# A change to a kernel

A Trainium2 kernel in raw Bass. Each change is traced through the code before it is run; then its result is given, and at the end why.

## The inputs

From the reference program:

~~~python
kernel_name = 'mk_early_fusion_embed_d2_tok_img768_r4_28ceae'
~~~

The reference program's inputs, by name, type and shape:

~~~text
x: float32 [32, 3, 96, 96]
x_txt: int32 [32, 128]
mask_BS_i2_0: int32 [32, 128]
L0_tok_W_repr: float32 [5, 3]
L0_tok_b_repr: float32 [5]
L0_tok_W_proj: float32 [5, 192, 256]
L0_tok_b_proj: float32 [5, 192]
L0_txt_token_table: float32 [8000, 192]
L0_txt_segm_table: float32 [3, 192]
L0_attn_Wqkv: float32 [576, 192]
L0_attn_Wproj: float32 [192, 192]
L0_attn_Wv: float32 [16, 256]
L0_attn_bv: float32 [16]
L0_ffn_gate_weight: float32 [8, 192]
L0_ffn_w1: float32 [8, 192, 768]
L0_ffn_b1: float32 [8, 768]
L0_ffn_w2: float32 [8, 768, 192]
L0_ffn_b2: float32 [8, 192]
L1_attn_Wq: float32 [192, 192]
L1_attn_bq: float32 [192]
L1_attn_Wk: float32 [192, 192]
L1_attn_bk: float32 [192]
L1_attn_Wv: float32 [192, 192]
L1_attn_bv: float32 [192]
L1_attn_Wo: float32 [192, 192]
L1_attn_bo: float32 [192]
L1_attn_rel_emb: float32 [65, 16]
L1_ffn_gate_w: float32 [8, 192]
L1_ffn_gate_b: float32 [8]
L1_ffn_W1: float32 [8, 192, 192]
L1_ffn_B1: float32 [8, 192]
L1_ffn_W3: float32 [8, 192, 192]
L1_ffn_B3: float32 [8, 192]
L1_ffn_W2: float32 [8, 96, 192]
L1_ffn_B2: float32 [8, 192]
L1_ffn_Ws1: float32 [192, 192]
L1_ffn_Bs1: float32 [192]
L1_ffn_Ws3: float32 [192, 192]
L1_ffn_Bs3: float32 [192]
L1_ffn_Ws2: float32 [96, 192]
L1_ffn_Bs2: float32 [192]
~~~

## The kernel

This version passes the check below. Parts that the changes do not touch are left out, as marked.

~~~python
from contextlib import ExitStack
import numpy as np
import concourse.bass as bass
from concourse import mybir
F32 = mybir.dt.float32
I32 = mybir.dt.int32
BF16 = mybir.dt.bfloat16
ALU = mybir.AluOpType
ACT = mybir.ActivationFunctionType
AX = mybir.AxisListType.X
B = 32
NI = 36
NT = 128
T = NI + NT
S = B * T
D = 192
G = 2
GF = D // G
# ... lines 19 to 56 left out
def wait_reuse(eng, sem, value):
    if not (isinstance(value, int) and value <= 0):
        eng.wait_ge(sem, value)
# ... lines 60 to 62 left out
def build_attention0(nc, h_in, h_out, c):
    with ExitStack() as ctx:
        def sb(name, shape):
            return ctx.enter_context(nc.sbuf_tensor("a0_" + name, shape, F32))
        def ps(name, shape):
            return ctx.enter_context(nc.psum_tensor("a0_" + name, shape, F32))
        def sem(name):
            return nc.alloc_semaphore(name="a0_" + name)
        ident = sb("ident", [128, 128])
# ... lines 72 to 84 left out
        stats = sb("stats", [TR, 2, 6])
# ... lines 86 to 88 left out
        xn = sb("xn", [TR, 2, D])
        xt = sb("xt", [GF, G, T])
# ... lines 91 to 134 left out
        xn_ready = sem("xn_ready")
        xt_done = sem("xt_done")
        xt_copied = sem("xt_copied")
# ... lines 138 to 149 left out
        logits_done = sem("logits_done")
# ... lines 151 to 154 left out
        turned = sem("turned")
        turned_copied = sem("turned_copied")
# ... lines 157 to 166 left out
        block = ctx.enter_context(nc.Block())
# ... lines 168 to 441 left out
QG = 3
# ... lines 443 to 446 left out
def build_attention1(nc, h_in, h_out, c):
    with ExitStack() as ctx:
        def sb(name, shape):
            return ctx.enter_context(nc.sbuf_tensor("a1_" + name, shape, F32))
        def ps(name, shape):
            return ctx.enter_context(nc.psum_tensor("a1_" + name, shape, F32))
        def sem(name):
            return nc.alloc_semaphore(name="a1_" + name)
        ident = sb("ident", [128, 128])
# ... lines 456 to 469 left out
        stats = sb("stats", [TR, 2, 6])
# ... lines 471 to 473 left out
        xn = sb("xn", [TR, 2, D])
        xt = [sb(f"xt{p}", [GF, G, T]) for p in range(2)]
# ... lines 476 to 501 left out
        stats_ready = sem("stats_ready")
# ... lines 503 to 505 left out
        xn_ready = sem("xn_ready")
        xt_done = sem("xt_done")
        xt_copied = sem("xt_copied")
# ... lines 509 to 518 left out
        turned = sem("turned")
# ... lines 520 to 534 left out
        block = ctx.enter_context(nc.Block())
# ... lines 536 to 668 left out
        def _(act):
# ... lines 670 to 675 left out
            def copy_qk(b, p):
                act.wait_ge(qk_done, b + 1)
                for o in range(2 * G):
                    nc.scalar.activation(qk[p][:, o, 0:T], p_q[0:GF, o // 3, (o % 3) * T:(o % 3 + 1) * T], ACT.Identity,
                                         bias=bqk[:, o:o + 1], scale=SCALE if o < G else 1.0).then_inc(qk_copied, 1)
            def second(b, p, place):
# ... lines 682 to 688 left out
                for k in range(NG3 + 2):
                    if k < NG3:
                        act.wait_ge(ntop_ready, NG3 * b + k + 1)
                        wait_reuse(act, turned, NG3 * b + max(k - 2, 0))
                        for i in range(QG):
                            at = QG * k + i
# ... lines 695 to 707 left out
        def _(pe):
# ... lines 709 to 789 left out
            def project_out(b, p):
                pe.wait_ge(ct_copied, b + 1)
                pe.wait_ge(v_ready, b + 2 if not isinstance(b, int) else min(b + 2, B))
# ... lines 793 to 801 left out
NTILE = S // 128
CH = 4
# ... lines 804 to 806 left out
M0 = H0 // 128
KEPT = 2 * S
E1 = 9
I1 = 96
PC = 256
# ... lines 812 to 815 left out
def in_pairs(eng, step):
    for p in range(2):
        step(p, p)
    with eng.Fori(1, NTILE // 2) as pair:
        for p in range(2):
            step(pair * 2 + p, p)
    step(NTILE - 1, 0)
def over_chunks(eng, step):
    step(0, CH)
    with eng.Fori(1, NCH) as i:
        step(i, CH)
    step(NCH, NTILE - NCH * CH)
@stage
def build_norm(nc, pre, h_in, ident_in, gate_in, t, n_gate):
    with ExitStack() as ctx:
        def sb(name, shape):
            return ctx.enter_context(nc.sbuf_tensor(pre + name, shape, F32))
        def sem(name):
            return nc.alloc_semaphore(name=pre + name)
        h, xt, logits, ident = t["h"], t.get("xt"), t["logits"], t["ident"]
        wg = sb("wg", [GF, G, n_gate])
        stats = sb("stats", [128, NTILE, 6])
        mean = sb("mean", [128, NTILE])
        gap = sb("gap", [128, NTILE])
# ... lines 840 to 845 stand in the diff
        p_x = ctx.enter_context(nc.psum_tensor(pre + "p_x", [128, 2, 512], F32))
        p_l = ctx.enter_context(nc.psum_tensor(pre + "p_l", [128, 512], F32))
        loaded = sem("loaded")
        half_ready = sem("half_ready")
        stats_ready = sem("stats_ready")
# ... lines 851 to 853 left out
        xn_ready = sem("xn_ready")
        xt_done = sem("xt_done")
        xs_copied = sem("xs_copied")
        xt_copied = sem("xt_copied")
        row_copied = sem("row_copied")
        logits_done = sem("logits_done")
        block = ctx.enter_context(nc.Block())
        @block.sync
        def _(sp):
            sp.dma_start(h[:], h_in.rearrange("(t p) f -> p t f", p=128)).then_inc(loaded, 16)
            sp.dma_start(wg[:], gate_in).then_inc(loaded, 16)
            sp.dma_start(ident[:], ident_in).then_inc(loaded, 16)
# ... lines 866 to 880 stand in the diff
            nc.vector.tensor_tensor(var[:], stats[:, :, 2], stats[:, :, 5], ALU.add).then_inc(vec, 1)
            dve.wait_ge(vec, 3)
            nc.vector.tensor_scalar(mean[:], mean[:], 0.5, None, ALU.mult).then_inc(vec, 1)
            nc.vector.scalar_tensor_tensor(sq[:], gap[:], 0.25, gap[:], ALU.mult, ALU.mult).then_inc(vec, 1)
            nc.vector.tensor_scalar(var[:], var[:], 1.0 / D, EPS, ALU.mult, ALU.add).then_inc(vec, 1)
            dve.wait_ge(vec, 6)
# ... lines 887 to 903 stand in the diff
        @block.scalar
# ... lines 905 to 913 stand in the diff
        @block.tensor
# ... lines 915 to 931 stand in the diff
    dve.wait_ge(vec, at + 1)
    nc.vector.tensor_tensor(shifted[:], logits[:], stat[:].unsqueeze(2).broadcast_to(wide), ALU.subtract
# ... lines 934 to 936 left out
    dve.wait_ge(vec, at + 3)
    nc.vector.reciprocal(stat[:], stat[:]).then_inc(vec, 1)
    dve.wait_ge(vec, at + 4)
    nc.vector.tensor_tensor(logits[:], shifted[:], stat[:].unsqueeze(2).broadcast_to(wide), ALU.mult
                            ).then_inc(vec, 1)
    dve.wait_ge(vec, at + 5)
    return at + 5
@stage
def build_gate0(nc, c, t):
    with ExitStack() as ctx:
        def sb(name, shape, dt=F32):
            return ctx.enter_context(nc.sbuf_tensor("g0_" + name, shape, dt))
        def sem(name):
            return nc.alloc_semaphore(name="g0_" + name)
        NB = 30
        logits, gate = t["logits"], t["gate"]
# ... lines 953 to 958 left out
        before = sb("before", [128, E0 * NTILE])
# ... lines 960 to 966 left out
        ones = sb("ones", [128, 128])
# ... lines 968 to 971 left out
        loaded = sem("loaded")
# ... lines 973 to 983 left out
        block = ctx.enter_context(nc.Block())
        @block.sync
        def _(sp):
            for dst, src in ((bits[:], c["bits"]), (bits_f[:], c["bits_f"]), (ones[:], c["ones"]),
                             (lower[:], c["lower"])):
                sp.dma_start(dst, src).then_inc(loaded, 16)
        @block.scalar
        def _(act):
            act.wait_ge(vec, 2)
            nc.scalar.activation(shifted[:], shifted[:], ACT.Exp).then_inc(exp_done, 1)
        @block.vector
        def _(dve):
            dve.wait_ge(loaded, 64)
            at = expert_softmax(nc, dve, vec, 0, exp_done, logits, shifted, stat, E0)
# ... lines 998 to 1036 left out
        def _(pe):
            pe.wait_ge(loaded, 64)
            with pe.Fori(0, NB) as i:
                pe.wait_ge(counted, i + 1)
                nc.tensor.matmul(p_c[:, 0:1], ones[:], count[:], start=True, stop=True).then_inc(summed, 1)
            pe.wait_ge(masks_ready, 2)
            nc.tensor.matmul(p_c[:, 1:2], ones[:], count[:], start=True, stop=True)
            flat = ties[:].rearrange("p e t -> p (e t)")
            nc.tensor.matmul(p_r[:, 0:E0 * NTILE], lower[:], flat, start=True, stop=True)
            nc.tensor.matmul(p_t[:, 0:E0 * NTILE], ones[:], flat, start=True, stop=True).then_inc(ranks_done, 1)
@stage
def build_gate1(nc, c, t):
    with ExitStack() as ctx:
        def sb(name, shape, dt=F32):
            return ctx.enter_context(nc.sbuf_tensor("g1_" + name, shape, dt))
        def sem(name):
            return nc.alloc_semaphore(name="g1_" + name)
        E, GR = E1 - 1, (E1 - 1) // 2
        logits, gate = t["logits"], t["gate"]
        shifted = sb("shifted", [128, NTILE, E])
        stat = sb("stat", [128, NTILE])
        bias = sb("bias", [128, E])
# ... lines 1059 to 1061 left out
        earlier = sb("earlier", [128, E, E])
# ... lines 1063 to 1065 left out
        loaded = sem("loaded")
        vec = sem("vec")
        exp_done = sem("exp_done")
        block = ctx.enter_context(nc.Block())
        @block.sync
        def _(sp):
            sp.dma_start(bias[:], c["gate_b"].broadcast_to([128, E])).then_inc(loaded, 16)
            sp.dma_start(earlier[:], c["earlier"]).then_inc(loaded, 16)
        @block.scalar
        def _(act):
            act.wait_ge(vec, 2)
            nc.scalar.activation(shifted[:], shifted[:], ACT.Exp).then_inc(exp_done, 1)
        @block.vector
        def _(dve):
# ... lines 1080 to 1101 left out
            dve.wait_ge(loaded, 32)
# ... lines 1103 to 1110 left out
            ranks(biased[:], E, rank[:])
            link(nc.vector.tensor_scalar(rank[:], rank[:], 2.0, None, ALU.is_lt))
# ... lines 1113 to 1167 stand in the diff
            return ctx.enter_context(nc.sbuf_tensor(pre + name, shape, dt))
        def sem(name):
            return nc.alloc_semaphore(name=pre + name)
        E, ET = 8, 8 * NTILE
        gate, table, chosen = t["gate"], t["table"], t["chosen"]
# ... lines 1173 to 1177 left out
        ones = sb("ones", [128, 128])
        zeros = sb("zeros", [128, 2, D + 9])
        sel = sb("sel", [128, E, NTILE])
        tot = sb("tot", [128, ET])
        before = sb("before", [128, E, NTILE])
# ... lines 1183 to 1201 left out
        loaded = sem("loaded")
# ... lines 1203 to 1213 left out
        block = ctx.enter_context(nc.Block())
        @block.sync
        def _(sp):
            for dst, src in consts:
                sp.dma_start(dst, src).then_inc(loaded, 16)
            sp.dma_start(rows[0:S, :].rearrange("(t p) f -> p t f", p=128), t["rows"][:]).then_inc(stored, 16)
# ... lines 1220 to 1227 left out
        def _(pool):
            nc.gpsimd.memset(ones[:], 1.0).then_inc(cleared, 1)
            nc.gpsimd.memset(zeros[:], 0.0).then_inc(cleared, 1)
# ... lines 1231 to 1270 left out
            def step(i, p):
                wait_reuse(dve, listed, i - 1)
                for hot, x, n, ready in ((hi_hot, hi, SLOTS, hi_ready), (lo_hot, lo, 128, lo_ready)):
                    nc.vector.tensor_tensor(
                        hot[p][:], iota[:, 0:n].unsqueeze(1).broadcast_to([128, E, n]),
                        x[:, bass.ds(i, 1), :].rearrange("p a e -> p (a e)").unsqueeze(2).broadcast_to([128, E, n]),
                        ALU.is_equal).then_inc(ready, 1)
# ... lines 1278 to 1287 left out
        def _(act):
            act.wait_ge(loaded, 16 * len(consts))
            def step(i, p):
                act.wait_ge(hi_ready, i + 1)
                wait_reuse(act, listed, i - 1)
                nc.scalar.activation(hi_val[p][:, :, 0, :], hi_hot[p][:], ACT.Copy, scale=part[:, 1:2]
                                     ).then_inc(val_ready, 1)
                nc.scalar.activation(hi_val[p][:, :, 1, :], hi_hot[p][:], ACT.Copy, scale=iota[:, bass.ds(i, 1)]
                                     ).then_inc(val_ready, 1)
            in_pairs(act, step)
        @block.tensor
        def _(pe):
            pe.wait_ge(loaded, 16 * len(consts))
# ... lines 1301 to 1304 left out
            nc.tensor.matmul(p_t[:, 0:ET], ones[:], flat, start=True, stop=True).then_inc(counted, 1)
            def step(i, p):
                pe.wait_ge(lo_ready, i + 1)
                pe.wait_ge(val_ready, 2 * i + 2)
                for e in range(E):
                    mm = nc.tensor.matmul(p_s[:, 0:2 * SLOTS], lo_hot[p][:, e, :],
                                          hi_val[p][:, e, :, :].rearrange("p v s -> p (v s)"),
                                          start=(isinstance(i, int) and i == 0 and e == 0),
                                          stop=(isinstance(i, int) and i == NTILE - 1 and e == E - 1))
                mm.then_inc(listed, 1)
            in_pairs(pe, step)
def ahead(i, s, n):
    i, s = i + (s + n) // 4, (s + n) % 4
    return None if isinstance(i, int) and 4 * i + s >= NCHK else (i, s)
# ... lines 1319 to 1326 left out
@stage
def build_sparse0(nc, c, t, rows, h_out):
    with ExitStack() as ctx:
        def sb(name, shape, dt=F32):
            return ctx.enter_context(nc.sbuf_tensor("s0_" + name, shape, dt))
# ... lines 1332 to 1350 stand in the diff
        p_y = ctx.enter_context(nc.psum_tensor("s0_p_y", [128, 2, 512], F32))
        p_xt = p_x[0:GF, 0:G * PC].rearrange("p (g t) -> p g t", g=G)
        one_ready = sem("one_ready")
# ... lines 1354 to 1357 left out
        w2_in = [sem(f"w2_in{s}") for s in range(4)]
        turned = sem("turned")
# ... lines 1360 to 1365 stand in the diff
        y_ready = sem("y_ready")
        scattered = sem("scattered")
        block = ctx.enter_context(nc.Block())
        @block.gpsimd
        def _(pool):
            nc.gpsimd.memset(one[:], 1.0).then_inc(one_ready, 1)
            pool.wait_ge(one_ready, 1)
# ... lines 1373 to 1389 left out
            def step(i, s):
                ch = 4 * i + s
                pool.wait_ge(y_ready, ch + 1)
                wait_reuse(pool, scattered, 32 * ch)
                carry(1, ch)
                for a in range(2):
                    nc.gpsimd.indirect_dma_start(h_out[:, :],
                                                 bass.IndirectOffsetOnAxis(ap=at[s][:, a:a + 1], axis=0),
                                                 y[s][a][:], None, compute_op=ALU.add).then_inc(scattered, 16)
                nxt = ahead(i, s, 3)
                if nxt:
                    gather(*nxt)
# ... lines 1402 to 1406 left out
        def _(dve):
            def indices(i, s):
                wait_reuse(dve, scattered, 32 * (4 * i + s - 3))
                nc.vector.tensor_copy(at[s][:], table[:, bass.ds(4 * i + s, 1), :].rearrange("p a k -> p (a k)")
                                      ).then_inc(at_ready, 1)
            def copy_xt(i, s):
                dve.wait_ge(turned, 4 * i + s + 1)
# ... lines 1414 to 1422 stand in the diff
                                            chosen[:, bass.ds(ch, 1), :].rearrange("p a e -> p (a e)"), ALU.mult
                                            ).then_inc(picked_ready, 1)
                dve.wait_ge(picked_ready, 2 * ch + 2)
                nc.vector.reduce_sum(gate_s[s][:], picked[:], AX).then_inc(gate_ready, 1)
                nxt = ahead(i, s, 1)
                if nxt:
# ... lines 1429 to 1438 stand in the diff
            in_fours(dve, step)
        @block.scalar
        def _(act):
            def step(i, s):
                ch = 4 * i + s
                act.wait_ge(w2_in[s], 16 * i + 16)
                for k in range(M0):
# ... lines 1446 to 1452 stand in the diff
            def turn(i, s):
                pe.wait_ge(x_in[s], 32 * i + 32)
                wait_reuse(pe, xt_copied, 4 * i + s)
# ... lines 1456 to 1459 left out
                mm.then_inc(turned, 1)
            def first(i, s, k):
                ch = 4 * i + s
                if k == 0:
                    pe.wait_ge(xt_copied, ch + 1)
                    pe.wait_ge(w1_in[s], 16 * i + 16)
                wait_reuse(pe, gelu_done, M0 * ch + k - 1)
# ... lines 1467 to 1470 left out
            def second(i, s, k):
                ch = 4 * i + s
                if k == 0:
                    pe.wait_ge(w2_in[s], 16 * i + 16)
                    wait_reuse(pe, y_ready, ch - 1)
                pe.wait_ge(gelu_done, M0 * ch + k + 1)
# ... lines 1477 to 1481 left out
            def step(i, s):
                nxt = ahead(i, s, 1)
                for k in range(M0):
                    if k + 1 < M0:
                        first(i, s, k + 1)
                    elif nxt:
                        first(*nxt, 0)
                    second(i, s, k)
                    if k == 2 and nxt:
                        turn(*nxt)
# ... lines 1492 to 1495 left out
def build_sparse1(nc, c, t, rows, h_out):
    with ExitStack() as ctx:
        def sb(name, shape, dt=F32):
            return ctx.enter_context(nc.sbuf_tensor("s1_" + name, shape, dt))
        def sem(name):
            return nc.alloc_semaphore(name="s1_" + name)
        E = E1 - 1
        W2, B13 = G * 4 * I1, G * 4 * I1 + D
        ALPHA, LIMIT = 1.702, 7.0
        RW = rows.shape[1]
        table, chosen = t["table"], t["chosen"]
# ... lines 1507 to 1513 stand in the diff
        lin = sb("lin", [I1, PC])
# ... lines 1515 to 1521 stand in the diff
        gate_s = [sb(f"gate_s{s}", [128, 2]) for s in range(4)]
        y = [[sb(f"y{s}{a}", [128, D]) for a in range(2)] for s in range(4)]
        p_x = ctx.enter_context(nc.psum_tensor("s1_p_x", [128, 512], F32))
        p_h = ctx.enter_context(nc.psum_tensor("s1_p_h", [128, 2, 4, PC], F32))
        p_y = ctx.enter_context(nc.psum_tensor("s1_p_y", [128, 2, 512], F32))
        p_xt = p_x[0:GF, 0:G * PC].rearrange("p (g t) -> p g t", g=G)
        one_ready = sem("one_ready")
# ... lines 1529 to 1532 left out
        turned = sem("turned")
        xt_copied = sem("xt_copied")
# ... lines 1535 to 1538 left out
        h3_copied = sem("h3_copied")
# ... lines 1540 to 1544 left out
        act_ready = sem("act_ready")
        second_done = sem("second_done")
        y_ready = sem("y_ready")
        scattered = sem("scattered")
        block = ctx.enter_context(nc.Block())
# ... lines 1550 to 1556 stand in the diff
            def gather(i, s):
                ch = 4 * i + s
                pool.wait_ge(at_ready, ch + 1)
                carry(0, ch)
                for a in range(2):
                    nc.gpsimd.indirect_dma_start(x[s][a][:], None, rows[:, :],
# ... lines 1563 to 1569 stand in the diff
                pool.wait_ge(y_ready, ch + 1)
                wait_reuse(pool, scattered, 32 * ch)
                carry(1, ch)
                for a in range(2):
                    nc.gpsimd.indirect_dma_start(h_out[:, :],
                                                 bass.IndirectOffsetOnAxis(ap=at[s][:, a:a + 1], axis=0),
                                                 y[s][a][:], None, compute_op=ALU.add).then_inc(scattered, 16)
                nxt = ahead(i, s, 3)
# ... lines 1578 to 1584 left out
        def _(dve):
            def indices(i, s):
                wait_reuse(dve, scattered, 32 * (4 * i + s - 3))
                nc.vector.tensor_copy(at[s][:], table[:, bass.ds(4 * i + s, 1), :].rearrange("p a k -> p (a k)")
                                      ).then_inc(at_ready, 1)
            def swiglu(i, s):
                ch = 4 * i + s
                dve.wait_ge(w_in[s], 16 * i + 16)
# ... lines 1593 to 1599 stand in the diff
                nc.vector.tensor_scalar(xg[:], prod[:, 0, :], LIMIT, None, ALU.min).then_inc(xg_ready, 1)
                nc.vector.tensor_scalar(xl[:], prod[:, 1, :], -LIMIT, LIMIT, ALU.max, ALU.min).then_inc(xl_ready, 1)
                dve.wait_ge(xg_ready, ch + 1)
                dve.wait_ge(xl_ready, ch + 1)
                nc.vector.scalar_tensor_tensor(lin[:], xl[:], 1.0, xg[:], ALU.add, ALU.mult).then_inc(lin_ready, 1)
# ... lines 1605 to 1616 stand in the diff
                                            chosen[:, bass.ds(ch, 1), :].rearrange("p a e -> p (a e)"), ALU.mult
                                            ).then_inc(picked_ready, 1)
                dve.wait_ge(picked_ready, 2 * ch + 2)
                nc.vector.reduce_sum(gate_s[s][:], picked[:], AX).then_inc(gate_ready, 1)
                nxt = ahead(i, s, 1)
                if nxt:
                    swiglu(*nxt)
                dve.wait_ge(gate_ready, ch + 1)
                dve.wait_ge(second_done, ch + 1)
                for a in range(2):
# ... lines 1627 to 1632 stand in the diff
            in_fours(dve, step)
        @block.scalar
        def _(act):
            def copy_xt(i, s):
                act.wait_ge(turned, 4 * i + s + 1)
                nc.scalar.copy(xt[s % 2][:], p_xt).then_inc(xt_copied, 1)
            def step(i, s):
                ch = 4 * i + s
                act.wait_ge(w_in[s], 16 * i + 16)
                act.wait_ge(h3_done, ch + 1)
# ... lines 1643 to 1649 stand in the diff
                act.wait_ge(xg_ready, ch + 1)
                wait_reuse(act, act_ready, ch)
                nc.scalar.activation(sg[:], xg[:], ACT.Sigmoid, scale=ALPHA).then_inc(sg_ready, 1)
# ... lines 1653 to 1655 left out
        def _(pe):
            def turn(i, s):
                pe.wait_ge(x_in[s], 32 * i + 32)
                wait_reuse(pe, xt_copied, 4 * i + s)
# ... lines 1660 to 1663 left out
                mm.then_inc(turned, 1)
            def first(i, s):
                ch = 4 * i + s
                pe.wait_ge(xt_copied, ch + 1)
                pe.wait_ge(w_in[s], 16 * i + 16)
                for half, done in ((2, h3_done), (0, h1_done)):
                    if half == 2:
                        wait_reuse(pe, h3_copied, 2 * (ch - 1))
                    else:
# ... lines 1673 to 1679 stand in the diff
            def second(i, s):
                ch = 4 * i + s
                wait_reuse(pe, y_ready, ch - 1)
                pe.wait_ge(act_ready, ch + 1)
                for a in range(2):
                    mm = nc.tensor.matmul(p_y[:, s % 2, a * D:(a + 1) * D], act_t[s % 2][:, a * 128:(a + 1) * 128],
                                          w[s][:, W2:W2 + D], start=True, stop=True)
                mm.then_inc(second_done, 1)
            def step(i, s):
                nxt = ahead(i, s, 1)
                if nxt:
                    first(*nxt)
                nxt = ahead(i, s, 2)
# ... lines 1693 to 1698 stand in the diff
            in_fours(pe, step)
@stage
def build_shared(nc, c, t, h_acc, h_out):
    with ExitStack() as ctx:
        def sb(name, shape):
            return ctx.enter_context(nc.sbuf_tensor("sh_" + name, shape, F32))
        def sem(name):
            return nc.alloc_semaphore(name="sh_" + name)
        ALPHA, LIMIT = 1.702, 7.0
        N = CH * 128
# ... lines 1709 to 1715 stand in the diff
        lin = sb("lin", [I1, N])
# ... lines 1717 to 1726 stand in the diff
        h3_copied = sem("h3_copied")
        prod_ready = sem("prod_ready")
# ... lines 1729 to 1732 left out
        act_ready = sem("act_ready")
        second_done = sem("second_done")
        added = sem("added")
        stored = sem("stored")
        block = ctx.enter_context(nc.Block())
        @block.sync
        def _(sp):
            for dst, src in ((w13[:], c["shared_w13"]), (w2[:], c["shared_w2"]), (b13[:], c["shared_b13"])):
                sp.dma_start(dst, src).then_inc(w_in, 16)
            def load(i, n):
                wait_reuse(sp, h_in, 16 * i)
                sp.dma_start(h[:, bass.ds(i * CH, n), :],
                             h_acc[0:S, :].rearrange("(t p) f -> p t f", p=128)[:, bass.ds(i * CH, n), :]
                             ).then_inc(h_in, 16)
            def store(i, n):
                sp.wait_ge(added, i + 1)
                sp.dma_start(h_out.rearrange("(t p) f -> p t f", p=128)[:, bass.ds(i * CH, n), :],
                             h[:, bass.ds(i * CH, n), :]).then_inc(stored, 16)
# ... lines 1751 to 1756 stand in the diff
            def step(i, n):
                w = n * 128
                act.wait_ge(h3_done, i + 1)
                wait_reuse(act, prod_ready, 2 * i)
                for o in range(2):
                    nc.scalar.activation(h3[:, o, 0:w], p_h[0:I1, 2 + o, 0:w], ACT.Identity,
                                         bias=b13[:, 2 + o:3 + o]).then_inc(h3_copied, 1)
                act.wait_ge(xg_ready, i + 1)
                wait_reuse(act, act_ready, i)
                nc.scalar.activation(sg[:, 0:w], xg[:, 0:w], ACT.Sigmoid, scale=ALPHA).then_inc(sg_ready, 1)
            over_chunks(act, step)
        @block.vector
        def _(dve):
            dve.wait_ge(w_in, 48)
            def step(i, n):
                w = n * 128
                dve.wait_ge(h1_done, i + 1)
                dve.wait_ge(h3_copied, 2 * i + 2)
# ... lines 1775 to 1779 left out
                nc.vector.tensor_scalar(xg[:, 0:w], prod[:, 0, 0:w], LIMIT, None, ALU.min).then_inc(xg_ready, 1)
                nc.vector.tensor_scalar(xl[:, 0:w], prod[:, 1, 0:w], -LIMIT, LIMIT, ALU.max, ALU.min
# ... lines 1782 to 1784 left out
                nc.vector.scalar_tensor_tensor(lin[:, 0:w], xl[:, 0:w], 1.0, xg[:, 0:w], ALU.add, ALU.mult
                                               ).then_inc(lin_ready, 1)
# ... lines 1787 to 1793 stand in the diff
                    at = h[:, bass.ds(i * CH + a, 1), :].rearrange("p a f -> p (a f)")
                    v = nc.vector.tensor_tensor(at, at, p_y[:, a // 2, (a % 2) * D:(a % 2 + 1) * D], ALU.add)
                v.then_inc(added, 1)
            over_chunks(dve, step)
# ... lines 1798 to 1803 stand in the diff
                    if half == 2:
                        wait_reuse(pe, h3_copied, 2 * i)
# ... lines 1806 to 1812 left out
            def second(i, n):
                pe.wait_ge(act_ready, i + 1)
                wait_reuse(pe, added, i)
# ... lines 1816 to 1828 left out
def build_moe(nc, layer, h_in, h_out, c):
    ne = (E0, E1)[layer]
    n_gate = 8
    rows = nc.dram_tensor(f"rows{layer}", (S + 256, D + ne), F32, kind="Internal").ap()
    h_acc = h_out if layer == 0 else nc.dram_tensor("h_acc1", (S + 256, D), F32, kind="Internal").ap()
    with ExitStack() as ctx:
        def sb(name, shape, dt=F32):
            return ctx.enter_context(nc.sbuf_tensor(f"f{layer}_{name}", shape, dt))
        t = {"ident": sb("ident", [128, 128]), "table": sb("table", [128, NCHK, 4], I32),
             "chosen": sb("chosen", [128, NCHK, 8])}
        if layer == 1:
            t["xt"] = sb("xt", [GF, G, S])
        with ExitStack() as routing:
            def sb(name, shape):
                return routing.enter_context(nc.sbuf_tensor(f"f{layer}_{name}", shape, F32))
            t.update(h=sb("h", [128, NTILE, D]), logits=sb("logits", [128, NTILE, n_gate]),
                     rows=sb("rows", [128, NTILE, D + ne]))
# ... lines 1846 to 1853 stand in the diff
CIN = 3
PP = 256
# ... lines 1856 to 1863 left out
def build_embed(nc, h_out, c, token_table, segm_table):
    with ExitStack() as ctx:
        def sb(name, shape, dt=F32):
            return ctx.enter_context(nc.sbuf_tensor("em_" + name, shape, dt))
        def sem(name):
            return nc.alloc_semaphore(name="em_" + name)
# ... lines 1870 to 1874 left out
        ones = sb("ones", [128, 128])
# ... lines 1876 to 1901 left out
        block = ctx.enter_context(nc.Block())
# ... lines 1903 to 1925 left out
        def _(pool):
            nc.gpsimd.memset(ones[:], 1.0).then_inc(ones_ready, 1)
            pool.wait_ge(rows_ready, 2)
            for b in range(B):
                for dst, at, table in ((tok, row[0], token_table), (seg, row[1], segm_table)):
                    nc.gpsimd.indirect_dma_start(
                        dst[:, b, :], None, table[:, :], bass.IndirectOffsetOnAxis(ap=at[:, b:b + 1], axis=0)
                    ).then_inc(gathered[b // TB], 16)
# ... lines 1934 to 1985 left out
        def _(act):
            for i, (b0, nb) in enumerate(IT):
                act.wait_ge(image_done, i + 1)
                if i >= 2:
                    act.wait_ge(image_stored[i % 2], 16 * sum(n for _, n in IT[i % 2:i:2]))
                nc.scalar.copy(img[i % 2][0:nb * NI, :], p_i[0:nb * NI, i % 2, 0:D]).then_inc(image_copied, 1)
# ... lines 1992 to 2002 left out
def layout(x):
    c = {}
    f32 = np.float32
    ident = np.eye(128, dtype=f32)
# ... lines 2007 to 2054 left out
    c["f0_ident"] = ident
    c["f0_gate_w"] = by_groups(x["L0_ffn_gate_weight"].T)
    power = 2 ** np.arange(29, -1, -1)
    c["f0_bits"] = np.broadcast_to(power.astype(np.int32), (128, 30))
    c["f0_bits_f"] = np.broadcast_to(power.astype(f32), (128, 30))
    c["f0_ones"] = np.ones((128, 128), f32)
# ... lines 2061 to 2068 stand in the diff
        c[f + "iota"] = np.broadcast_to(np.arange(128, dtype=f32), (128, 128))
        c[f + "part"] = (col[:, None] + np.arange(2)).astype(f32)
        c[f + "dummy"] = (S + slot_tile % 2 * 128 + col[:, None]).astype(f32)
        c[f + "starts"] = np.broadcast_to(np.arange(MAX_CH, dtype=f32) * PC, (128, MAX_CH))
    w1, w3, w2, b1, b3, b2 = (np.concatenate([x["L1_ffn_" + a], x["L1_ffn_" + s][None]])
                              for a, s in (("W1", "Ws1"), ("W3", "Ws3"), ("W2", "Ws2"),
                                           ("B1", "Bs1"), ("B3", "Bs3"), ("B2", "Bs2")))
    c["f1_ident"] = ident
    c["f1_gate_w"] = by_groups(x["L1_ffn_gate_w"].T)
    c["f1_gate_b"] = x["L1_ffn_gate_b"][None]
    n = E1 - 1
    c["f1_earlier"] = np.broadcast_to(np.tril(np.ones((n, n), f32), -1), (128, n, n))
# ... lines 2081 to 2091 stand in the diff
    from concourse.bass_utils import run_bass_kernel_spmd
    nc = bacc.Bacc("TRN2", target_bir_lowering=False, num_devices=1)
# ... lines 2094 to 2101 left out
~~~

## The check

Each version is built for the chip and then run in the instruction-level simulator with its race detector on. The run must end, and the outputs must be finite and agree with the reference within bounds. A version can fail by a data race, a semaphore race, a deadlock, NaN or inf, wrong values, a read of memory that it has not written, or a refusal by the build. The simulator fills memory that was never written with NaN and refuses most reads of bytes that still belong to an earlier tile.

## Change 1, to the kernel above

~~~diff
--- before.py
+++ after.py
@@ -840,6 +840,7 @@
         sq = sb("sq", [128, NTILE])
         var = sb("var", [128, NTILE])
         half = sb("half", [128, NTILE])
+        ones = sb("ones", [128, D])
         rstd = sb("rstd", [128, NTILE])
         xn = [sb(f"xn{p}", [128, D]) for p in range(2)]
         xs = [sb(f"xs{p}", [GF, G, 128]) for p in range(2)]
@@ -866,15 +867,24 @@
         @block.gpsimd
         def _(pool):
             nc.gpsimd.memset(half[:], -0.5).then_inc(half_ready, 1)
-            pool.wait_ge(half_ready, 1)
+            nc.gpsimd.memset(ones[:], 1.0).then_inc(half_ready, 1)
+            pool.wait_ge(half_ready, 2)
             pool.wait_ge(var_ready, 1)
             nc.gpsimd.tensor_tensor(rstd[:], var[:], half[:], ALU.pow).then_inc(rstd_ready, 1)
+            def step(i, p):
+                pool.wait_ge(xn_ready, i + 1)
+                nc.gpsimd.tensor_tensor(t["rows"][:, bass.ds(i, 1), 0:D].rearrange("p a f -> p (a f)"), xn[p][:],
+                                        ones[:], ALU.mult).then_inc(row_copied, 1)
+            in_pairs(pool, step)
         @block.vector
         def _(dve):
             dve.wait_ge(loaded, 48)
-            with dve.Fori(0, NTILE) as i:
-                nc.vector.bn_stats(stats[:, bass.ds(i, 1), :].rearrange("p a s -> p (a s)"),
-                                   h[:, bass.ds(i, 1), :].rearrange("p a f -> p (a f)")).then_inc(stats_ready, 1)
+            def chunk_stats(i, n):
+                for a in range(n):
+                    nc.vector.bn_stats(stats[:, bass.ds(i * CH + a, 1), :].rearrange("p a s -> p (a s)"),
+                                       h[:, bass.ds(i * CH + a, 1), :].rearrange("p a f -> p (a f)")
+                                       ).then_inc(stats_ready, 1)
+            over_chunks(dve, chunk_stats)
             dve.wait_ge(stats_ready, NTILE)
             nc.vector.tensor_tensor(mean[:], stats[:, :, 1], stats[:, :, 4], ALU.add).then_inc(vec, 1)
             nc.vector.tensor_tensor(gap[:], stats[:, :, 1], stats[:, :, 4], ALU.subtract).then_inc(vec, 1)
@@ -887,17 +897,19 @@
             nc.vector.tensor_tensor(var[:], var[:], sq[:], ALU.add).then_inc(var_ready, 1)
             dve.wait_ge(rstd_ready, 1)
             def step(i, p):
-                wait_reuse(dve, xt_done, i)
+                wait_reuse(dve, row_copied, i - 1)
+                wait_reuse(dve, xt_done, i - 1)
                 nc.vector.tensor_scalar(xn[p][:], h[:, bass.ds(i, 1), :].rearrange("p a f -> p (a f)"),
                                         mean[:, bass.ds(i, 1)], rstd[:, bass.ds(i, 1)], ALU.subtract, ALU.mult
                                         ).then_inc(xn_ready, 1)
-                dve.wait_ge(xn_ready, i + 1)
-                nc.vector.tensor_copy(t["rows"][:, bass.ds(i, 1), 0:D].rearrange("p a f -> p (a f)"), xn[p][:]
-                                      ).then_inc(row_copied, 1)
-                if xt is not None:
-                    dve.wait_ge(xs_copied, i + 1)
-                    nc.vector.tensor_copy(xt[:, :, bass.ds(i * 128, 128)], xs[p][:]).then_inc(xt_copied, 1)
+                if xt is not None and not (isinstance(i, int) and i == 0):
+                    keep(i - 1, 1 - p)
+            def keep(i, p):
+                dve.wait_ge(xs_copied, i + 1)
+                nc.vector.tensor_copy(xt[:, :, bass.ds(i * 128, 128)], xs[p][:]).then_inc(xt_copied, 1)
             in_pairs(dve, step)
+            if xt is not None:
+                keep(NTILE - 1, 0)
             dve.wait_ge(logits_done, NTILE)
             nc.vector.tensor_copy(logits[:], p_l[:, 0:NTILE * n_gate].rearrange("p (t e) -> p t e", e=n_gate)
                                   ).then_inc(vec, 1)
@@ -905,9 +917,9 @@
         def _(act):
             def step(i, p):
                 act.wait_ge(xt_done, i + 1)
-                wait_reuse(act, logits_done, i)
+                wait_reuse(act, logits_done, i - 1)
                 if xt is not None:
-                    wait_reuse(act, xt_copied, i)
+                    wait_reuse(act, xt_copied, i - 1)
                 nc.scalar.copy(xs[p][:], p_x[0:GF, p, 0:G * 128].rearrange("p (g t) -> p g t", g=G)
                                ).then_inc(xs_copied, 1)
             in_pairs(act, step)
@@ -915,17 +927,21 @@
         def _(pe):
             def step(i, p):
                 pe.wait_ge(xn_ready, i + 1)
-                wait_reuse(pe, xs_copied, i)
+                wait_reuse(pe, xs_copied, i - 1)
                 for g in range(G):
                     mm = nc.tensor.transpose(p_x[0:GF, p, g * 128:(g + 1) * 128], xn[p][:, g * GF:(g + 1) * GF],
                                              ident[:])
                 mm.then_inc(xt_done, 1)
+                if not (isinstance(i, int) and i == 0):
+                    gate_logits(i - 1, 1 - p)
+            def gate_logits(i, p):
                 pe.wait_ge(xs_copied, i + 1)
                 for g in range(G):
                     mm = nc.tensor.matmul(p_l[:, bass.ds(i * n_gate, n_gate)], xs[p][:, g, :], wg[:, g, :],
                                           start=(g == 0), stop=(g == G - 1))
                 mm.then_inc(logits_done, 1)
             in_pairs(pe, step)
+            gate_logits(NTILE - 1, 0)
 def expert_softmax(nc, dve, vec, at, exp_done, logits, shifted, stat, n):
     wide = [128, NTILE, n]
     nc.vector.tensor_reduce(stat[:], logits[:], AX, ALU.max).then_inc(vec, 1)
@@ -1113,55 +1129,6 @@
             link(nc.vector.tensor_tensor(gate[:, :, 0:E], logits[:], rank[:], ALU.mult))
             link(nc.vector.memset(gate[:, :, E:E1], 1.0))
 @stage
-def build_bias2(nc, pre, ne, b2_in, t):
-    with ExitStack() as ctx:
-        def sem(name):
-            return nc.alloc_semaphore(name=pre + name)
-        h, gate, ident = t["h"], t["gate"], t["ident"]
-        b2 = ctx.enter_context(nc.sbuf_tensor(pre + "b2", [ne, D], F32))
-        gate_s = [ctx.enter_context(nc.sbuf_tensor(f"{pre}gate_s{p}", [128, ne], F32)) for p in range(2)]
-        gate_t = [ctx.enter_context(nc.sbuf_tensor(f"{pre}gate_t{p}", [ne, 128], F32)) for p in range(2)]
-        p_g = ctx.enter_context(nc.psum_tensor(pre + "p_g", [128, 2, 512], F32))
-        p_b = ctx.enter_context(nc.psum_tensor(pre + "p_b", [128, 2, 512], F32))
-        loaded = sem("loaded")
-        picked = sem("picked")
-        turned = sem("turned")
-        turned_copied = sem("turned_copied")
-        bias_done = sem("bias_done")
-        added = sem("added")
-        block = ctx.enter_context(nc.Block())
-        @block.sync
-        def _(sp):
-            sp.dma_start(b2[:], b2_in).then_inc(loaded, 16)
-        @block.scalar
-        def _(act):
-            def step(i, p):
-                wait_reuse(act, turned, i)
-                nc.scalar.copy(gate_s[p][:], gate[:, bass.ds(i, 1), :].rearrange("p a e -> p (a e)")
-                               ).then_inc(picked, 1)
-                act.wait_ge(turned, i + 1)
-                wait_reuse(act, bias_done, i)
-                nc.scalar.copy(gate_t[p][:], p_g[0:ne, p, 0:128]).then_inc(turned_copied, 1)
-            in_pairs(act, step)
-        @block.tensor
-        def _(pe):
-            pe.wait_ge(loaded, 16)
-            def step(i, p):
-                pe.wait_ge(picked, i + 1)
-                wait_reuse(pe, turned_copied, i)
-                nc.tensor.transpose(p_g[0:ne, p, 0:128], gate_s[p][:], ident[:]).then_inc(turned, 1)
-                pe.wait_ge(turned_copied, i + 1)
-                wait_reuse(pe, added, i)
-                nc.tensor.matmul(p_b[:, p, 0:D], gate_t[p][:], b2[:], start=True, stop=True).then_inc(bias_done, 1)
-            in_pairs(pe, step)
-        @block.vector
-        def _(dve):
-            def step(i, p):
-                dve.wait_ge(bias_done, i + 1)
-                at = h[:, bass.ds(i, 1), :].rearrange("p a f -> p (a f)")
-                nc.vector.tensor_tensor(at, at, p_b[:, p, 0:D], ALU.add).then_inc(added, 1)
-            in_pairs(dve, step)
-@stage
 def build_dispatch(nc, pre, w2_rows, c, t, h_out, rows):
     with ExitStack() as ctx:
         def sb(name, shape, dt=F32):
@@ -1332,19 +1299,21 @@
         def sem(name):
             return nc.alloc_semaphore(name="s0_" + name)
         NR = 3
+        B1, B2 = M0 * D, M0 * D + M0
         RW = rows.shape[1]
         table, chosen = t["table"], t["chosen"]
         w1_rows, w2_rows = c["w1"], c["w2"]
         at = [sb(f"at{s}", [128, 4], I32) for s in range(4)]
         x = [[sb(f"x{s}{a}", [128, RW]) for a in range(2)] for s in range(4)]
         w1 = [sb(f"w1{s}", [GF, G * H0]) for s in range(4)]
-        w2 = [sb(f"w2{s}", [128, M0 * D + M0]) for s in range(4)]
+        w2 = [sb(f"w2{s}", [128, B2 + D]) for s in range(4)]
         xt = [sb(f"xt{s}", [GF, G, PC]) for s in range(2)]
         hid = [sb(f"hid{k}", [128, PC]) for k in range(NR)]
         one = sb("one", [128, 1])
         carrier = sb("carrier", [128, 2])
         picked = sb("picked", [128, 2, E0])
         gate_s = [sb(f"gate_s{s}", [128, 2]) for s in range(4)]
+        with_b2 = sb("with_b2", [128, 2, D])
         y = [[sb(f"y{s}{a}", [128, D]) for a in range(2)] for s in range(4)]
         p_x = ctx.enter_context(nc.psum_tensor("s0_p_x", [128, 512], F32))
         p_h = ctx.enter_context(nc.psum_tensor("s0_p_h", [128, 2, 512], F32))
@@ -1360,6 +1329,7 @@
         xt_copied = sem("xt_copied")
         picked_ready = sem("picked_ready")
         gate_ready = sem("gate_ready")
+        b2_added = sem("b2_added")
         first_done = sem("first_done")
         gelu_done = sem("gelu_done")
         second_done = sem("second_done")
@@ -1414,9 +1384,6 @@
                 nc.vector.tensor_copy(xt[s % 2][:], p_xt).then_inc(xt_copied, 1)
             def step(i, s):
                 ch = 4 * i + s
-                nxt = ahead(i, s, 3)
-                if nxt:
-                    indices(*nxt)
                 dve.wait_ge(x_in[s], 32 * i + 32)
                 for a in range(2):
                     nc.vector.tensor_tensor(picked[:, a, :], x[s][a][:, D:D + E0],
@@ -1429,10 +1396,18 @@
                     copy_xt(*nxt)
                 dve.wait_ge(gate_ready, ch + 1)
                 dve.wait_ge(second_done, M0 * ch + M0)
+                wait_reuse(dve, y_ready, ch)
+                nc.vector.tensor_tensor(with_b2[:], p_y[:, s % 2, 0:2 * D].rearrange("p (a f) -> p a f", a=2),
+                                        w2[s][:, B2:B2 + D].unsqueeze(1).broadcast_to([128, 2, D]), ALU.add
+                                        ).then_inc(b2_added, 1)
+                dve.wait_ge(b2_added, ch + 1)
                 for a in range(2):
-                    v = nc.vector.tensor_scalar(y[s][a][:], p_y[:, s % 2, a * D:(a + 1) * D], gate_s[s][:, a:a + 1], None,
+                    v = nc.vector.tensor_scalar(y[s][a][:], with_b2[:, a, :], gate_s[s][:, a:a + 1], None,
                                                 ALU.mult)
                 v.then_inc(y_ready, 1)
+                nxt = ahead(i, s, 3)
+                if nxt:
+                    indices(*nxt)
             for s in range(3):
                 indices(0, s)
             copy_xt(0, 0)
@@ -1446,7 +1421,7 @@
                     act.wait_ge(first_done, M0 * ch + k + 1)
                     wait_reuse(act, second_done, M0 * ch + k - NR + 1)
                     nc.scalar.activation(hid[k % NR][:], p_h[:, k % 2, 0:PC], ACT.Gelu_apprx_tanh,
-                                         bias=w2[s][:, M0 * D + k:M0 * D + k + 1]).then_inc(gelu_done, 1)
+                                         bias=w2[s][:, B1 + k:B1 + k + 1]).then_inc(gelu_done, 1)
             in_fours(act, step)
         @block.tensor
         def _(pe):
@@ -1507,7 +1482,7 @@
         w_rows = c["w"]
         at = [sb(f"at{s}", [128, 4], I32) for s in range(4)]
         x = [[sb(f"x{s}{a}", [128, RW]) for a in range(2)] for s in range(4)]
-        w = [sb(f"w{s}", [GF, B13 + 4]) for s in range(4)]
+        w = [sb(f"w{s}", [I1 + 1, B13 + 4]) for s in range(4)]
         xt = [sb(f"xt{s}", [GF, G, PC]) for s in range(2)]
         h3 = sb("h3", [I1, 2, PC])
         prod = sb("prod", [I1, 2, PC])
@@ -1515,7 +1490,7 @@
         xg = sb("xg", [I1, PC])
         xl = sb("xl", [I1, PC])
         sg = sb("sg", [I1, PC])
-        act_t = [sb(f"act_t{p}", [I1, PC]) for p in range(2)]
+        act_t = [sb(f"act_t{p}", [I1 + 1, PC]) for p in range(2)]
         one = sb("one", [128, 1])
         carrier = sb("carrier", [128, 2])
         picked = sb("picked", [128, 2, E])
@@ -1550,7 +1525,10 @@
         @block.gpsimd
         def _(pool):
             nc.gpsimd.memset(one[:], 1.0).then_inc(one_ready, 1)
-            pool.wait_ge(one_ready, 1)
+            for p in range(2):
+                pool.wait_ge(one_ready, p + 1)
+                nc.gpsimd.memset(act_t[p][I1:I1 + 1, :], 1.0).then_inc(one_ready, 1)
+            pool.wait_ge(one_ready, 3)
             def carry(k, ch):
                 wait_reuse(pool, carried[k], ch)
                 nc.gpsimd.tensor_tensor(carrier[:, k:k + 1], one[:], one[:], ALU.mult).then_inc(carried[k], 1)
@@ -1563,7 +1541,7 @@
                                                  bass.IndirectOffsetOnAxis(ap=at[s][:, a:a + 1], axis=0)
                                                  ).then_inc(x_in[s], 16)
                 nc.gpsimd.indirect_dma_start(w[s][:], None, w_rows[:, :],
-                                             bass.IndirectOffsetOnAxis(ap=at[s][0:GF, 2:3], axis=0)
+                                             bass.IndirectOffsetOnAxis(ap=at[s][0:I1 + 1, 3:4], axis=0)
                                              ).then_inc(w_in[s], 16)
             def step(i, s):
                 ch = 4 * i + s
@@ -1593,7 +1571,7 @@
                 dve.wait_ge(h1_done, ch + 1)
                 dve.wait_ge(h3_copied, 2 * ch + 2)
                 for o in range(2):
-                    nc.vector.scalar_tensor_tensor(prod[:, o, :], p_h[0:I1, s % 2, o, :], w[s][:, B13 + o:B13 + o + 1],
+                    nc.vector.scalar_tensor_tensor(prod[:, o, :], p_h[0:I1, s % 2, o, :], w[s][0:I1, B13 + o:B13 + o + 1],
                                                    h3[:, o, :], ALU.add, ALU.mult).then_inc(prod_ready, 1)
                 dve.wait_ge(prod_ready, 2 * ch + 2)
                 wait_reuse(dve, sg_ready, ch)
@@ -1605,12 +1583,9 @@
                 dve.wait_ge(lin_ready, ch + 1)
                 dve.wait_ge(sg_ready, ch + 1)
                 wait_reuse(dve, second_done, ch - 1)
-                nc.vector.tensor_tensor(act_t[s % 2][:], lin[:], sg[:], ALU.mult).then_inc(act_ready, 1)
+                nc.vector.tensor_tensor(act_t[s % 2][0:I1, :], lin[:], sg[:], ALU.mult).then_inc(act_ready, 1)
             def step(i, s):
                 ch = 4 * i + s
-                nxt = ahead(i, s, 3)
-                if nxt:
-                    indices(*nxt)
                 dve.wait_ge(x_in[s], 32 * i + 32)
                 for a in range(2):
                     nc.vector.tensor_tensor(picked[:, a, :], x[s][a][:, D:D + E],
@@ -1627,6 +1602,9 @@
                     v = nc.vector.tensor_scalar(y[s][a][:], p_y[:, s % 2, a * D:(a + 1) * D], gate_s[s][:, a:a + 1], None,
                                                 ALU.mult)
                 v.then_inc(y_ready, 1)
+                nxt = ahead(i, s, 3)
+                if nxt:
+                    indices(*nxt)
             for s in range(3):
                 indices(0, s)
             swiglu(0, 0)
@@ -1643,7 +1621,7 @@
                 wait_reuse(act, prod_ready, 2 * ch)
                 for o in range(2):
                     nc.scalar.activation(h3[:, o, :], p_h[0:I1, s % 2, 2 + o, :], ACT.Identity,
-                                         bias=w[s][:, B13 + 2 + o:B13 + 3 + o]).then_inc(h3_copied, 1)
+                                         bias=w[s][0:I1, B13 + 2 + o:B13 + 3 + o]).then_inc(h3_copied, 1)
                 nxt = ahead(i, s, 1)
                 if nxt:
                     copy_xt(*nxt)
@@ -1673,7 +1651,7 @@
                         wait_reuse(pe, prod_ready, 2 * (ch - 1))
                     for o in range(half, half + 2):
                         for g in range(G):
-                            mm = nc.tensor.matmul(p_h[0:I1, s % 2, o, :], w[s][:, (g * 4 + o) * I1:(g * 4 + o + 1) * I1],
+                            mm = nc.tensor.matmul(p_h[0:I1, s % 2, o, :], w[s][0:GF, (g * 4 + o) * I1:(g * 4 + o + 1) * I1],
                                                   xt[s % 2][:, g, :], start=(g == 0), stop=(g == G - 1),
                                                   skip_group_check=True)
                     mm.then_inc(done, 1)
@@ -1693,6 +1671,7 @@
                 if nxt:
                     turn(*nxt)
                 second(i, s)
+            pe.wait_ge(one_ready, 3)
             turn(0, 0)
             first(0, 0)
             turn(0, 1)
@@ -1709,7 +1688,7 @@
         xt = t["xt"]
         h = sb("h", [128, NTILE, D])
         w13 = sb("w13", [GF, G, 4, I1])
-        w2 = sb("w2", [I1, D])
+        w2 = sb("w2", [I1 + 1, D])
         b13 = sb("b13", [I1, 4])
         h3 = sb("h3", [I1, 2, N])
         prod = sb("prod", [I1, 2, N])
@@ -1717,10 +1696,11 @@
         xg = sb("xg", [I1, N])
         sg = sb("sg", [I1, N])
         xl = sb("xl", [I1, N])
-        act_t = sb("act_t", [I1, N])
+        act_t = sb("act_t", [I1 + 1, N])
         p_h = ctx.enter_context(nc.psum_tensor("sh_p_h", [128, 4, 512], F32))
         p_y = ctx.enter_context(nc.psum_tensor("sh_p_y", [128, 2, 512], F32))
         w_in = sem("w_in")
+        one_ready = sem("one_ready")
         h_in = sem("h_in")
         h3_done = sem("h3_done")
         h1_done = sem("h1_done")
@@ -1751,6 +1731,9 @@
             over_chunks(sp, load)
             over_chunks(sp, store)
             sp.wait_ge(stored, 16 * (NCH + 1))
+        @block.gpsimd
+        def _(pool):
+            nc.gpsimd.memset(act_t[I1:I1 + 1, :], 1.0).then_inc(one_ready, 1)
         @block.scalar
         def _(act):
             act.wait_ge(w_in, 48)
@@ -1787,7 +1770,7 @@
                 dve.wait_ge(lin_ready, i + 1)
                 dve.wait_ge(sg_ready, i + 1)
                 wait_reuse(dve, second_done, i)
-                nc.vector.tensor_tensor(act_t[:, 0:w], lin[:, 0:w], sg[:, 0:w], ALU.mult).then_inc(act_ready, 1)
+                nc.vector.tensor_tensor(act_t[0:I1, 0:w], lin[:, 0:w], sg[:, 0:w], ALU.mult).then_inc(act_ready, 1)
                 dve.wait_ge(h_in, 16 * i + 16)
                 dve.wait_ge(second_done, i + 1)
                 for a in range(n):
@@ -1798,6 +1781,7 @@
         @block.tensor
         def _(pe):
             pe.wait_ge(w_in, 48)
+            pe.wait_ge(one_ready, 1)
             def first(i, n):
                 w = n * 128
                 for half, done in ((2, h3_done), (0, h1_done)):
@@ -1846,8 +1830,7 @@
             t["gate"] = t["rows"][:, :, D:D + ne]
             build_norm(nc, f"n{layer}_", h_in, c["ident"], c["gate_w"], t, n_gate)
             (build_gate0, build_gate1)[layer](nc, c, t)
-            build_bias2(nc, f"b{layer}_", ne, c["b2"], t)
-            build_dispatch(nc, f"d{layer}_", (128, I1)[layer], c, t, h_acc, rows)
+            build_dispatch(nc, f"d{layer}_", (128, I1 + 1)[layer], c, t, h_acc, rows)
         (build_sparse0, build_sparse1)[layer](nc, c, t, rows, h_acc)
         if layer == 1:
             build_shared(nc, c, t, h_acc, h_out)
@@ -2061,8 +2044,7 @@
     c["f0_w1"] = x["L0_ffn_w1"].reshape(E0, G, GF, H0).transpose(0, 2, 1, 3).reshape(E0 * GF, G * H0)
     w2 = x["L0_ffn_w2"].reshape(E0, M0, 128, D).transpose(0, 2, 1, 3).reshape(E0 * 128, M0 * D)
     b1 = x["L0_ffn_b1"].reshape(E0, M0, 128).transpose(0, 2, 1).reshape(E0 * 128, M0)
-    c["f0_w2"] = np.concatenate([w2, b1], axis=1)
-    c["f0_b2"] = x["L0_ffn_b2"]
+    c["f0_w2"] = np.concatenate([w2, b1, np.repeat(x["L0_ffn_b2"], 128, axis=0)], axis=1)
     slot_tile = np.arange(SLOTS)
     for f in ("f0_", "f1_"):
         c[f + "lower"] = np.triu(np.ones((128, 128), f32), 1)
@@ -2081,11 +2063,15 @@
     w = np.stack([w1, w3]).reshape(2, E1, G, GF, I1, 2)
     w13 = w.transpose(1, 3, 2, 0, 5, 4).reshape(E1, GF, G * 4 * I1)
     b13 = np.stack([b1, b3]).reshape(2, E1, I1, 2).transpose(1, 2, 0, 3).reshape(E1, I1, 4)
-    c["f1_w"] = np.concatenate([w13, w2, b13], axis=2)[:n].reshape(n * GF, -1)
+    w2 = np.concatenate([w2, b2[:, None, :]], axis=1)
+    packed = np.zeros((n, I1 + 1, G * 4 * I1 + D + 4), f32)
+    packed[:, 0:GF, 0:G * 4 * I1] = w13[:n]
+    packed[:, :, G * 4 * I1:-4] = w2[:n]
+    packed[:, 0:I1, -4:] = b13[:n]
+    c["f1_w"] = packed.reshape(n * (I1 + 1), -1)
     c["f1_shared_w13"] = w13[n].reshape(GF, G, 4, I1)
     c["f1_shared_w2"] = w2[n]
     c["f1_shared_b13"] = b13[n]
-    c["f1_b2"] = b2
     return c
 def kernel(**inputs):
     from concourse import bacc
~~~

### Trace

1. Hunks in order.
- `build_norm`: new `ones`; the `rows` copy moves to GpSimd; statistics run through `over_chunks`; `xn`, `xs` and `p_x` waits loosen from `i` to `i - 1`; `keep` and `gate_logits` trail by one tile.
- `build_bias2` goes, with `p_g`, `p_b` and its semaphores.
- `build_sparse0`: `w2` widens by D, new `with_b2` and `b2_added`, `indices(*nxt)` moves to the end of the DVE step, the gelu bias column becomes `B1 + k`.
- `build_sparse1`: `w` and `act_t` get 97 rows, GpSimd fills row 96 of `act_t`, the weight gather uses `at` column 3, `indices` moves, slices are cut to `0:I1` and `0:GF`.
- `build_shared`: `w2` and `act_t` get 97 rows; new `one_ready`.
- `build_moe` and `layout`: 97 rows for layer 1, and packed b2.

2. Norm trips. S = 32*164 = 5248, so NTILE = 41. `in_pairs` runs 0, 1, then 2..39, then step(40, 0). Statistics: CH = 4, and with ten full chunks the tail is tile 40, so `stats_ready` reaches 41 as `dve.wait_ge(stats_ready, NTILE)` asks. NCH's line is left out; with ten full chunks the tail form `NTILE - NCH * CH` covers the tile that is left.

3. Is `xn[p]` overwritten too early? At tile i the slot holds tile i-2. Its readers are the transpose and the GpSimd multiply. `wait_reuse(dve, row_copied, i - 1)` and `wait_reuse(dve, xt_done, i - 1)` require tiles 0..i-2 finished. At i = 2 both ask 1; at i = 40 both ask 39. Tiles 0 and 1 need no wait. Closed.

4. `xs[p]` and `p_x`. ACT at tile i waits `logits_done >= i-1` and `xt_copied >= i-1`, so both readers of tile i-2 are done. PE waits `xs_copied >= i-1` before rewriting bank p, while ACT may be reading the other bank of the two-bank `p_x`. `gate_logits(i - 1, 1 - p)` and `keep(i - 1, 1 - p)` use the parity of i-1; the tail calls use (40, 0), which matches 40's parity.

5. Can the lag form a cycle? DVE at i publishes `xn`, then waits `xs_copied >= i`, which is ACT's tile i-1. That needs `xt_done >= i`, `logits_done >= i-2`, `xt_copied >= i-2`. PE's tile i-1 transpose needs `xn_ready >= i`, already given, and `xs_copied >= i-2`; its trailing logits for i-2 need `xs_copied >= i-1`. Every need points to an earlier tile, so no cycle arises, for i = 1, 20 or 40.

6. GpSimd in the norm. `half` and `ones` each increment `half_ready`, and `wait_ge(half_ready, 2)` precedes use of either. The multiply waits `xn_ready >= i+1`, reads SBUF only and writes `rows[..., 0:D]`; the gate stage writes columns from D. The Trainium skill bars GpSimd from PSUM, and no operand here lies there. `ones` costs 768 B, small.

7. Bias removal. `build_bias2` added gate times b2 to `h`. Layer 0 now forms gate*(p_y + b2); layer 1 gets b2 through row 96 of the second product; the shared expert, whose gate was 1.0, gets it through `w2[n]`. All nine b2 rows keep a place.

8. Sparse0's new add. Who wrote `w2[s][:, B2:B2 + D]`? `layout` appends `np.repeat(b2, 128, axis=0)`, E0*128 rows, matching the others; width M0*D + M0 + D equals `B2 + D`. DVE has no direct `w2_in` wait, but `second_done >= M0*ch + M0` comes from matmuls issued after PE waited `w2_in[s]`, so the order is transitive. `with_b2`: `y_ready >= ch` guards overwriting and `b2_added >= ch+1` guards the read, as the Trainium skill demands of a same-engine read-after-write on VectorE. One PSUM input and one SBUF input is legal. `p_y` bank s%2 is rewritten only after `y_ready` covers ch-2. The printed part of the GpSimd step gathers ch+3, slot of ch-1, after `y_ready >= ch+1`, so the late b2 read has ended; the gather's own body is left out.

9. Moved `indices`. It also protected `y[s]`: formerly `scattered >= 32*ch` preceded the write of `y`. Is y now unprotected? Step ch-1 ends with `indices(ch+2)`, waiting `scattered >= 32*(ch-1)`: chunks 0..ch-2 scattered, while y[s] needs only ch-4. At ch = 4, step 3 waited 96, covering chunk 0. At the end, the last call is in step NCHK-4 and covers through NCHK-5; step NCHK-1 needs exactly NCHK-5. Closed. `at` slot (s+3)%4 belongs to ch-1, covered by `scattered >= 32*ch`.

10. Does the move let increments mix? Scatter ch may now run while DVE waits for 32*ch, but GpSimd itself waits 32*ch before issuing it, so the count cannot be filled early. Deadlock: GpSimd gathers ch+3 on `at_ready >= ch+4`, given at the end of DVE's step ch, which needs only scatters through ch-1, released by `y_ready >= ch`. No cycle, in both sparse stages.

11. Sparse1's 97 rows. `packed` is (8, 97, 964); columns 768:960 hold w2 with b2 as row 96, the last four b13. `w[s]` has 960+4 columns, and the gather names 97 indices, so all rows are written. Column 3 must be expert*97 + partition; `build_dispatch` receives `I1 + 1`, but its table arithmetic is left out. Layer 0 uses the same parameter as 128 for its w2 rows.

12. Row of ones. Memsets start at partition 96, a quadrant start, one row. `one_ready` goes 1, 2, 3 with a wait between; PE waits 3 before any matmul. DVE writes only `act_t[0:I1]`. K = 97 on both sides of `second`. Users of `w[s]` with 96-row partners are cut: first, h3 bias, prod scalar. Shared: PE waits `one_ready >= 1`, `w2` is 97 rows from `w2[n]`; its second product's lines are left out, and they are unchanged.

13. Weighing: no printed line fails. The riskiest new access is DVE's write of `y[s]` after the scattered wait moved; an earlier step's `wait_reuse(dve, scattered, 32 * (4 * i + s - 3))` closes it, through the last chunk. The residual doubt is the unseen table arithmetic for column 3. The forecast is a pass.

Verdict before the run: it passes the check (chance of passing: 85 in 100).

### Result

The version passed the check.

## Why change 1 passed

A near version failed with a data race:

~~~text
RaceCondition: Serialization hazard (Pool instruction with Q7 core 6 writing SBUF partitions 96-111 then Pool instruction with Q7 core 0 writing SBUF partitions 96-111): the earlier instruction is Pool instruction #1139 and engine Pool is only synchronized with Pool instructions through #1138 when the current instruction issues; two Q7 cores both reading, or both writing, the same 16 SBUF partitions at the same time can corrupt data and hang the Pool engine (seen on trn2 hardware). Make the Pool engine wait for the earlier instruction's completion before it issues the current one.
Earlier instruction:
[cut]
~~~

From that version to this one:

~~~diff
--- before.py
+++ after.py
@@ -1527,6 +1527,7 @@
             nc.gpsimd.memset(one[:], 1.0).then_inc(one_ready, 1)
             for p in range(2):
+                pool.wait_ge(one_ready, p + 1)
                 nc.gpsimd.memset(act_t[p][I1:I1 + 1, :], 1.0).then_inc(one_ready, 1)
-            pool.wait_ge(one_ready, 1)
+            pool.wait_ge(one_ready, 3)
             def carry(k, ch):
                 wait_reuse(pool, carried[k], ch)
~~~

The easiest place to break was the row of ones in `build_sparse1`. `memset(one[:], 1.0)` covers partitions 0 to 127 from start 0, so Q7 core 6 writes 96-111. `memset(act_t[p][I1:I1 + 1, :], 1.0)` starts at 96, and cores are counted from the operand's start, so core 0 writes partition 96. The buffers differ, yet two cores write the same 16 partitions.

The rule is the message's: the Pool engine must wait for the earlier instruction's completion. The Trainium skill's GPSIMD page adds that consecutive Pool instructions are no barrier between cores. The near version lacked `pool.wait_ge(one_ready, p + 1)`; its message names core 6 then core 0 on 96-111, likely the memset of `one` followed by that of `act_t[0]`. In the passing version the wait for 1 orders that pair, and the wait for 2 precedes the second fill.

The near version also had `pool.wait_ge(one_ready, 1)` where this one has 3. The value 3 finishes both fills before `carry` writes `carrier` over all partitions, where core 6 would follow core 0. A version with only that wait weakened was not run.

On a chip. No chip run of this version is shown, and a pass in the simulator leaves that open.

The trace in hindsight. Step 12 decided it: it recorded that `one_ready` goes "1, 2, 3 with a wait between", which are the lines the near version lacked. It gave them no Q7 core reason, and step 13 placed the main risk at the `y[s]` write instead, so the real hazard was closed without being named. The counts in steps 2, 3, 9 and 11 come out the same again. Steps 8, 11 and 12 leaned partly on left-out lines: the sparse0 gather body, the table arithmetic for column 3 and the shared second product. The pass settles these for the check.

To carry over. When a GpSimd instruction on an operand starting at a partition other than 0 is added beside full-height Pool instructions, count the Q7 cores from each operand's start and look for a completion wait between neighbours whose different cores write the same 16 partitions, even in different buffers.
